# A change to a kernel

A Trainium2 kernel in raw Bass. Each change is traced through the code before it is run; then its result is given, and at the end why.

## The inputs

The reference program's inputs, by name, type and shape:

~~~text
x: float32 [3125, 128]
src: int32 [103125]
dst: int32 [103125]
L0_gnn_Wl1: float32 [128, 128]
L0_gnn_bl1: float32 [128]
L0_gnn_Wr1: float32 [128, 128]
L0_gnn_Wl2: float32 [128, 128]
L0_gnn_bl2: float32 [128]
L0_gnn_Wr2: float32 [128, 128]
L1_gnn_W_self: float32 [128, 128]
L1_gnn_b_self: float32 [128]
L1_gnn_W_neigh: float32 [128, 128]
L1_gnn_b_neigh: float32 [128]
L2_gnn_W_neigh1: float32 [128, 128]
L2_gnn_W_self1: float32 [128, 128]
L2_gnn_b_self1: float32 [128]
L2_gnn_W_neigh2: float32 [128, 128]
L2_gnn_W_self2: float32 [128, 128]
L2_gnn_b_self2: float32 [128]
L2_gnn_W_neigh3: float32 [128, 128]
L2_gnn_W_self3: float32 [128, 128]
L2_gnn_b_self3: float32 [128]
L3_gnn_Wq: float32 [128, 128]
L3_gnn_bq: float32 [128]
L3_gnn_Wk: float32 [128, 128]
L3_gnn_bk: float32 [128]
L3_gnn_Wv: float32 [128, 128]
L3_gnn_bv: float32 [128]
L3_gnn_Wo: float32 [128, 128]
L3_gnn_bo: float32 [128]
L3_gnn_gamma1: float32 [128]
L3_gnn_beta1: float32 [128]
L3_gnn_gamma2: float32 [128]
L3_gnn_beta2: float32 [128]
~~~

## The kernel

This version passes the check below. Parts that the changes do not touch are left out, as marked.

~~~python
from contextlib import ExitStack
import concourse.bass as bass
from concourse import mybir
F32 = mybir.dt.float32
BF16 = mybir.dt.bfloat16
I32 = mybir.dt.int32
ALU = mybir.AluOpType
ACT = mybir.ActivationFunctionType
AX = mybir.AxisListType
ENG = mybir.EngineType
P = 128
N = 3125
E = 103125
D = 128
H = 8
DH = D // H
NT = -(-N // P)
NP = NT * P
NA = 3136
# ... lines 20 to 25 left out
GC = 4
GS = 6
GE = GC * GS * P
DT = 7
DN = DT * P
SKIP = 56
E0 = SKIP * GC * P
STACK_AT = NT - H
NG = -(-(E - E0) // GE)
NS = -(-E // (GC * P)) - SKIP
LASTBASE = N - P
LOWEST = 0.006737946999085467
QW = 42
QE = 8 * P
QN = GE // QE
# ... lines 41 to 46 left out
PEELED = 5
# ... lines 48 to 51 left out
PARTS = 3
YW = PARTS * D
# ... lines 54 to 56 left out
S_IN = (1, 2, 3, 4, 5, 6)
# ... lines 58 to 68 left out
class Num:
    def __init__(self, c, k=None, m=2):
        self.c, self.k, self.m = c, k, m
    def __add__(self, n):
        return Num(self.c + n, self.k, self.m)
    def __sub__(self, n):
        return self + -n
    def value(self, scale=1):
        return self.c * scale if self.k is None else self.k * (self.m * scale) + self.c * scale
    def slot(self, n=2):
        return self.c % n
    def count(self, engine, sem, held=None):
        if self.c > 0:
            engine.wait_ge(sem, self.value())
            if held is not None:
                engine.sem_inc(held, 1)
    def landed(self, engine, sems, held=None):
        if self.c >= 0:
            n = len(sems)
            turn = (self.c // n + 1) * 16
            engine.wait_ge(sems[self.slot(n)], turn if self.k is None else self.k * (self.m // n * 16) + turn)
            if held is not None:
                engine.sem_inc(held, 1)
class Chain:
    def __init__(self, engine, sem):
        self.engine, self.sem, self.steps, self.turned = engine, sem, 0, 0
# ... lines 95 to 102 left out
    def step(self, ins):
        self.start(ins)
        self.settle()
# ... lines 106 to 113 left out
def over_tiles(chain, step, lag, peeled=PEELED):
    for dt in range(peeled):
        before = chain.steps
# ... lines 117 to 123 left out
def over_tiles_ending(chain, step, lag, peeled=PEELED):
    for dt in range(peeled):
        before = chain.steps
# ... lines 127 to 133 left out
def peeled(p):
    return PEELED_LAST if p == 6 else PEELED
def exists(dt, lag):
    assert lag < PEELED
# ... lines 138 to 141 left out
def nth(passes, p, dt):
    return dt + NT * passes.index(p)
# ... lines 144 to 146 left out
def program(nc, t):
    with ExitStack() as ctx:
# ... lines 149 to 152 left out
        v.s = [dram(f"self_term{i}", (NP, D)) for i in range(2)]
        v.x = [dram(f"residual{i}", (NP, D)) for i in range(3)]
        v.h = dram("attention_input", (NP, D))
        v.kv = dram("keys_values", (NP, 2 * D))
        v.query_parts = dram("query_parts", (NP, YW), BF16)
        v.kt = dram("key_parts_turned", (NT * PARTS * P, P), BF16)
        v.qt = dram("query_parts_turned", (PARTS * P, DN), BF16)
        v.dense_counts = dram("dense_counts", (NP, DN), BF16)
        v.rel_rows = dram("group_rel_rows", (NC * P,), BF16)
        v.rel_cols = dram("group_rel_cols", (P, NC))
        v.ident = ctx.enter_context(nc.sbuf_tensor("ident", [P, P], F32))
        v.y_table = dram("y_table", (NP, YW), BF16)
        v.q_table = dram("q_table", (NP, D))
        v.totals = dram("totals", (NP, TW))
        v.odd = ctx.enter_context(nc.sbuf_tensor("odd_edges", [1, 1], I32))
        v.bases = ctx.enter_context(nc.sbuf_tensor("group_bases", [1, LEAD + NG + 4], I32))
        v.first_index = ctx.enter_context(nc.sbuf_tensor("first_index", [P, (GS - 1) * GC], I32))
        v.lane = ctx.enter_context(nc.sbuf_tensor("lane_f", [P, 1], F32))
# ... lines 171 to 176 stand in the diff
        with nc.If(odd < 1):
            dense_layers(nc, t, v, counts)
            attention(nc, t, v, counts)
        with nc.Else():
            dense_layers(nc, t, v, counts, by_edge=True)
            attention_by_edge(nc, t, v, counts)
class Room:
    def __init__(self, whole, start=0):
        self.whole, self.at = whole, start
    def take(self, name, shape, dt=F32):
        size = 1
        for n in shape[1:]:
            size *= n
        units = size * (1 if dt == BF16 else 2)
        piece = self.whole[0:shape[0], self.at:self.at + units]
        self.at += units + -units % 16
        assert self.at <= NT * NA + D, name
        piece = piece if dt == BF16 else piece.bitcast(dt)
        names = "abcd"[:len(shape) - 1]
        return piece.rearrange(f"p ({' '.join(names)}) -> p {' '.join(names)}", **dict(zip(names[1:], shape[2:])))
def phase(nc, stack, tag="", clear=False):
    handles = []
    def sb(name, shape, dt=F32):
        return stack.enter_context(nc.sbuf_tensor(name + tag, shape, dt))
    def ps(name, n):
        return [stack.enter_context(nc.psum_tensor(f"{name}{i}{tag}", [P, 512], F32)) for i in range(n)]
    def sem(name):
        if not clear:
            return stack.enter_context(nc.semaphore(name + tag))
        handles.append(nc.alloc_semaphore(name + tag))
        return handles[-1]
# ... lines 208 to 213 left out
def build_counts(nc, t, v, counts):
# ... lines 215 to 217 left out
    with ExitStack() as ctx:
        sb, ps, sem = phase(nc, ctx, "_build", clear=True)
# ... lines 220 to 246 left out
        words, ends = counts[:, :].bitcast(F32), (0, 3584, 10752, 30208, (NT * NA + D) // 2)
# ... lines 248 to 263 left out
        cols = counts[:, 0:NT * NA].rearrange("p (t n) -> p t n", n=NA)
# ... lines 265 to 275 left out
        held = sem("held")
        block = ctx.enter_context(nc.Block())
# ... lines 278 to 302 left out
        def _(pool):
# ... lines 304 to 334 left out
            def differences(g):
# ... lines 336 to 338 left out
                nc.gpsimd.tensor_tensor(square[:, g.slot(), :, :].rearrange("p (h c) n -> p h c n", h=2)[:, :, 0:BY_POOL, :],
                                        place.unsqueeze(1).unsqueeze(1).to_broadcast([P, 2, BY_POOL, P]),
                                        lows.unsqueeze(3).to_broadcast([P, 2, BY_POOL, P]), ALU.subtract).then_inc(diff_ready, 1)
# ... lines 342 to 350 left out
        def _(dve):
# ... lines 352 to 355 left out
            nc.vector.scalar_tensor_tensor(start_i[:, :], start_f[:, :], float(NA - WP), start_f[:, :], ALU.min, ALU.min).then_inc(start_ready, 1)
# ... lines 357 to 360 left out
            nc.vector.tensor_tensor(col_rel[:, :], dst_cols[:, :], col_base[:, :], ALU.subtract).then_inc(rel_ready, 1)
# ... lines 362 to 366 left out
            nc.vector.tensor_tensor(row_rel[:, :, :], dst_rows[:, :, :], row_base[:, :].unsqueeze(2).to_broadcast([P, CR, P]),
                                    ALU.subtract).then_inc(rel_ready, 1)
            chain.step(nc.vector.tensor_tensor(gap[:, :], v.bases[:, LEAD + 1:LEAD + NG + 1], v.bases[:, LEAD:LEAD + NG], ALU.subtract))
# ... lines 370 to 372 left out
            chain.step(nc.vector.tensor_scalar(gap_flag[:, 2:3], base_row[:, LEAD + NG + 4:LEAD + NG + 5], float(DN), None, ALU.is_ge))
# ... lines 374 to 383 left out
            for n in range(2):
                chain.step(nc.vector.tensor_tensor(pairs[0][:, :, n:n + 1], pairs[1][:, :, n:n + 1], pairs[2][:, :, 0:1], ALU.subtract))
# ... lines 386 to 411 left out
            def turn(k, last=False, flag=False):
                for j in range(UB // GB):
# ... lines 414 to 418 left out
                    _, first = nc.values_load_multi_w_load_instructions(
                        pair_starts[:, :, bass.ds(k * (UB // 2) + j * (GB // 2), GB // 2), 0], engines=(ENG.DVE,), min_val=0,
                        max_val=NA - WP, skip_runtime_bounds_check_because="bounded above by the min, below by the node numbers")
                    for i in range(GB):
# ... lines 423 to 425 left out
                        window = cols[:, :, bass.ds(first[i % 2 * (GB // 2) + i // 2], WP)]
# ... lines 427 to 464 left out
            def step(g):
                two_squares(g + 1)
                one_hot(g)
                other_squares(g + 1)
# ... lines 469 to 500 left out
def dense_layers(nc, t, v, counts, by_edge=False):
    RING = 4
    with ExitStack() as ctx:
        sb, ps, sem = phase(nc, ctx, "_by_edge" if by_edge else "", clear=by_edge)
        def sems(name, n=2):
            return [sem(f"{name}{i}") for i in range(n)]
# ... lines 507 to 515 left out
        kT = y3[0][:, 11:13, 0:2 * D].bitcast(F32)
        kT_part = y3[0][:, 13:15, 0:YW].rearrange("p a (k n) -> p a k n", k=PARTS)
        kT_rest = y3[0][:, 15, 0:2 * D].bitcast(F32)
# ... lines 519 to 540 left out
        w_in, w_q = sems("w_in"), sem("wq_in")
        s_ld, s_st, q_st, h_st = (sems(n) for n in ("s_ld", "s_st", "q_st", "h_st"))
        x_ld, x_st = (sems(n, RING) for n in ("x_ld", "x_st"))
        consts = sem("pass_consts")
        z_ready, z_read, out_ready, ss_ready, power_ready = (
            sem(n) for n in ("z_ready", "z_read", "out_ready", "ss_ready", "power_ready"))
# ... lines 547 to 549 left out
        h_ready, t_done, hT_ready, d_done, ys_ready, y_ready, s_ready = (
            sem(n) for n in ("h_ready", "t_done", "hT_ready", "d_done", "ys_ready", "y_ready", "s_ready"))
        bias_summed, part_ready, qkv_ready = sem("bias_summed"), sem("part_ready"), sem("qkv_ready")
# ... lines 553 to 559 stand in the diff
        dve_steps, act_steps, pool_steps, sp_steps = (sem(n) for n in ("p_dve", "p_act", "p_pool", "p_sp"))
        held = sem("held")
        WEIGHTS = [("L0_gnn_Wl1", "L0_gnn_Wr1"), ("L0_gnn_Wl2", "L0_gnn_Wr2"), ("L1_gnn_W_neigh", "L1_gnn_W_self"),
                   ("L2_gnn_W_neigh1", "L2_gnn_W_self1"), ("L2_gnn_W_neigh2", "L2_gnn_W_self2"),
                   ("L2_gnn_W_neigh3", "L2_gnn_W_self3"), ("L3_gnn_Wk", "L3_gnn_Wv")]
        BIASES = [("L0_gnn_bl1",), ("L0_gnn_bl2",), ("L1_gnn_b_self", "L1_gnn_b_neigh"), ("L2_gnn_b_self1",),
                  ("L2_gnn_b_self2",), ("L2_gnn_b_self3",), ("L3_gnn_bk", "L3_gnn_bv")]
        loads = [16 * (2 + len(b)) for b in BIASES]
# ... lines 568 to 573 stand in the diff
        def sync_passes(sp, passes):
            def load_weights(p):
                for n, name in enumerate(WEIGHTS[p]):
# ... lines 577 to 579 left out
            def load(p, dt):
                n = nth(ALL, p, dt)
                if p:
                    k = nth(S_IN, p, dt)
                    (k - 1).count(sp, out_ready, held)
                    nth(ALL, p - 1, dt).landed(sp, s_st, held)
                    sp.dma_start(s_in[:, k.slot(), :], rows(v.s[(p - 1) % 2], dt)).then_inc(s_ld[k.slot()], 16)
                if p in X_IN:
                    (n - (RING - 1)).count(sp, h_ready, held)
                    if p:
                        (nth(X_OUT, p, dt) - RING).landed(sp, x_st, held)
                    if p > 2:
                        nth(X_OUT, {3: 2, 6: 3}[p], dt).landed(sp, x_st, held)
                    k = nth(X_IN, p, dt)
                    sp.dma_start(x_in[:, k.slot(RING), :], rows(X_SRC[p], dt)).then_inc(x_ld[k.slot(RING)], 16)
                if p and by_edge:
                    k = nth(S_IN, p, dt)
                    (k - 1).count(sp, z_ready, held)
                    sp.dma_start(z_in[:, k.slot(), 0:D], rows(v.totals, dt)[:, 0:D]).then_inc(z_ld[k.slot()], 16)
                    sp.dma_start(z_in[:, k.slot(), YW:YW + H], rows(v.totals, dt)[:, D:TW]).then_inc(z_ld[k.slot()], 16)
            def load_next(p, dt):
                if dt.k is None and dt.c >= NT - 1:
                    if dt.c == NT - 1 and p < 6 and not by_edge:
# ... lines 603 to 605 left out
            def store_x(p, dt):
                if p in X_OUT:
                    k = nth(X_OUT, p, dt)
                    (k + 1).count(sp, x_ready, held)
                    sp.dma_start(rows(v.x[X_OUT.index(p)], dt), x_in[:, nth(X_IN, p, dt).slot(RING), :]).then_inc(x_st[k.slot(RING)], 16)
# ... lines 611 to 615 left out
            def store(p, dt):
# ... lines 617 to 620 left out
                else:
                    (dt + 1).count(sp, qkv_ready, held)
                    sp.dma_start(rows(v.kv, dt), qkv[:, dt.slot(), 0:2 * D]).then_inc(s_st[n.slot()], 16)
                    if by_edge:
                        sp.dma_start(rows(v.q_table, dt), qkv[:, dt.slot(), 2 * D:3 * D]).then_inc(q_st[dt.slot()], 16)
            def store_queries(p, dt):
                n = nth(ALL, p, dt)
                if p == 6 and not by_edge:
                    (n + 1).count(sp, y_ready, held)
                    sp.dma_start(rows(v.query_parts, dt), q_part[:, dt.slot(), :]).then_inc(q_st[dt.slot()], 16)
            def store_keys(p, dt):
                if p == 6 and not by_edge:
                    (dt + 1).count(sp, kT_split, held)
                    sp.dma_start(v.kt[bass.ds(dt.value(PARTS * P), PARTS * P), :].rearrange("(k p) n -> p k n", p=P),
                                 kT_part[:, dt.slot(), :, :]).then_inc(kT_st[dt.slot()], 16)
                    if dt.k is None and dt.c < DT:
# ... lines 637 to 648 stand in the diff
                sp.wait_ge(z_zeroed, passes[0] + 1)
            if 0 in passes:
# ... lines 651 to 655 left out
            for p in passes:
                if p == 6:
                    sp.wait_ge(z_ready, NT * 5)
                    sp.dma_start(wq, t["L3_gnn_Wq"]).then_inc(w_q, 16)
                    sp.dma_start(bq, t["L3_gnn_bq"].partition_broadcast(P)).then_inc(w_q, 16)
                    if not by_edge:
# ... lines 662 to 665 left out
                if p == 4 and not by_edge:
                    sp.dma_start(v.dense_counts.rearrange("(t p) n -> p t n", p=P),
                                 counts[:, 0:NT * NA].rearrange("p (t n) -> p t n", n=NA)[:, :, 0:DN]).then_inc(dense_st, 16)
                if p == passes[0] and p:
                    load(p, Num(0))
                def step(dt):
                    first = dt.k is None and dt.c == 0
                    if not (p == 0 and dt.k is None and dt.c < 2):
                        load_next(p, dt)
                    if p and first:
                        sp.wait_ge(d_done, NT * p)
                        sp.wait_ge(s_ready, NT * p)
                        if p < 6:
                            load_weights(p + 1)
                    stage(lambda d: store_x(p, d), dt, LAG[p][0] + 1)
                    stage(lambda d: store_h(p, d), dt, LAG[p][1] + 1)
# ... lines 682 to 689 stand in the diff
            for sem_, n in ((s_st, nth(ALL, 6, Num(NT - 1))), (x_st, nth(X_OUT, 6, Num(NT - 1))), (h_st, Num(NT - 1)),
                            (q_st, Num(NT - 1))):
                for back in range(len(sem_)):
# ... lines 693 to 701 stand in the diff
            if 0 in passes:
                chain.step(nc.gpsimd.memset(y3[0][:, :, YW:YW + 2], 1.0))
# ... lines 704 to 707 left out
            if by_edge:
# ... lines 709 to 733 left out
            def self_term(p, dt):
# ... lines 735 to 737 left out
                (n + 1).count(pool, ys_ready)
                (n - 2).landed(pool, s_st)
# ... lines 740 to 746 stand in the diff
                    pool.sem_inc(held, 1)
                    chain.step(nc.gpsimd.tensor_scalar(parts[:, 1, :], kT_rest, 1.0, None, ALU.mult))
                    nc.gpsimd.tensor_tensor(parts[:, 2, :], kT_rest, parts[:, 1, :], ALU.subtract).then_inc(kT_split, 1)
                    (dt + 1).count(pool, kT_split)
                    if dt.k is None and dt.c < DT:
                        (dt + 1).count(pool, qT_part_ready)
                        parts = qT_part[:, dt.slot(), :, :]
                        nc.gpsimd.tensor_tensor(kT_rest, qT[:, dt.slot(), :], parts[:, 0, :], ALU.subtract).then_inc(qT_rest, 1)
                        pool.wait_ge(qT_rest, 2 * dt.c + 1)
                        nc.gpsimd.tensor_scalar(parts[:, 1, :], kT_rest, 1.0, None, ALU.mult).then_inc(qT_rest, 1)
                        pool.wait_ge(qT_rest, 2 * dt.c + 2)
                        nc.gpsimd.tensor_tensor(parts[:, 2, :], kT_rest, parts[:, 1, :], ALU.subtract).then_inc(qT_split, 1)
                        (dt + 1).count(pool, qT_split)
            for p in passes:
                if p:
                    weights_landed(pool, p)
                if p == 6 and not by_edge:
# ... lines 764 to 768 left out
                def step(dt):
                    new_x, norm, _, last = LAG[p]
                    if p < 6:
                        stage(lambda d: self_term(p, d), dt, last + 1)
                    stage(lambda d: h_norm(p, d), dt, norm)
                    stage(lambda d: deviation(p, d), dt, new_x)
                    stage(lambda d: sum_norm(p, d), dt, 0)
                    stage(lambda d: split_turned(p, d), dt, PEELED - 2)
                over_tiles(chain, step, PEELED - 2 if p == 6 else LAG[p][3] + 1, peeled(p))
        def tensor_passes(pe, passes):
            chain = pe_chain
            pe.wait_ge(consts, 1)
            def transpose(p, dt):
# ... lines 782 to 784 left out
                if p == 6 and not by_edge and dt.k is None and 2 <= dt.c < DT + 2:
                    (dt - 1).count(pe, qT_read)
                nc.tensor.transpose(t_bank[n.slot()][:, 0:P], h[:, n.slot(), :], v.ident[:, :]).then_inc(t_done, 1)
            def products(p, dt):
# ... lines 789 to 800 left out
                if p == 6:
                    ins = nc.tensor.matmul(out_[:, 2 * D:3 * D], hT[:, n.slot(), :], wq, start=True, stop=True)
                    if not by_edge:
# ... lines 804 to 807 left out
                        if dt.k is None and dt.c < DT:
# ... lines 809 to 811 left out
            def bank(p, dt):
                return z_bank[nth(S_IN, p, dt).slot(AHEAD)]
            def product(p, dt, source):
                width = YW + 1 if p == 1 else YW
                return nc.tensor.matmul(bank(p, dt)[:, 0:width], counts[:, bass.ds(dt.value(P) + source * NA, P)],
                                        y3[(p - 1) % 2][:, source, 0:width], start=source == 0, stop=source == NT - 1)
            def source_for_first_tiles(d):
                (d + 1).count(pe, y_ready)
                for n in range(AHEAD):
                    nc.tensor.matmul(z_bank[n][:, 0:YW + 1], counts[:, bass.ds(d.value(NA) + n * P, P)],
# ... lines 822 to 825 left out
            def begin(p, number):
                for i in range(begun_products[p], min(begun_products[p] + number, AHEAD * EARLY)):
                    source, n = (i, 0) if i < EARLY else divmod(i - EARLY, AHEAD - 1)
                    n += i >= EARLY
                    if source == 0:
                        (nth(S_IN, p, Num(n)) - (AHEAD - 1)).count(pe, z_read)
# ... lines 832 to 836 left out
            def finish_first_pass(first):
                for source in range(first, NT):
                    pe.wait_ge(y_ready, source + 1)
                    for n in range(AHEAD):
                        ins = product(1, Num(n), source)
                        if source == NT - 1:
                            ins.then_inc(z_ready, 1)
            def neighbour_sum(p, dt):
                k = nth(S_IN, p, dt)
                begun = dt.k is None and dt.c < AHEAD
                if by_edge:
# ... lines 848 to 851 left out
                    nc.tensor.matmul(bank(p, dt)[:, 0:width], v.ident[:, :], z_in[:, k.slot(), 0:width],
                                     start=True, stop=True).then_inc(z_ready, 1)
# ... lines 854 to 859 left out
                first = begun_sources[p][dt.c] if begun else 0
                if first == 0:
                    (k - (AHEAD - 1)).count(pe, z_read)
                for source in range(first, NT):
# ... lines 864 to 866 left out
                    if source == NT - 1:
                        ins.then_inc(z_ready, 1)
# ... lines 869 to 875 left out
                    if source == max(first, LATE_TURN if begun else 0, TURN_AT[p][0]):
                        stage(lambda d: transpose(p, d), dt, TURNED[p])
                    if source == (NT - 1 if begun else max(first + 4, TURN_AT[p][1])):
                        stage(lambda d: products(p, d), dt, TURNED[p])
            for p in passes:
                weights_landed(pe, p)
                def step(dt):
                    if p and (dt.k is not None or dt.c < NT):
                        neighbour_sum(p, dt)
                        return
                    filling = dt.k is None and NT <= dt.c and 0 < p < 6 and not by_edge
                    if filling and dt.c == NT:
                        begin(p + 1, FILL[p][0])
                    stage(lambda d: transpose(p, d), dt, TURNED[p])
                    if filling:
                        begin(p + 1, FILL[p][1])
                    stage(lambda d: products(p, d), dt, TURNED[p])
                    if filling:
                        begin(p + 1, FILL[p][2])
                    if p == 0 and not by_edge:
                        stage(source_for_first_tiles, dt, PEELED - 1)
                if p == 1 and not by_edge:
                    finish_first_pass(NT + TURNED[0] - PEELED + 1)
                over_tiles(chain, step, TURNED[p], peeled(p))
        def scalar_passes(act, passes):
            chain = act_chain
            act.wait_ge(consts, 1)
            if 0 in passes and not by_edge:
# ... lines 904 to 920 left out
            def query_part(p, dt):
                if p == 6:
                    (dt + 1).count(act, qkv_ready)
                    if by_edge:
                        nth(ALL, p, dt - 1).count(act, y_ready)
                    else:
                        (dt - 2).landed(act, q_st)
                    nc.scalar.activation(q_part[:, dt.slot(), 0:D], qkv[:, dt.slot(), 2 * D:3 * D], ACT.Copy,
                                         scale=float(DH) ** -0.5).then_inc(part_ready, 1)
            def turned_parts(p, dt):
                if p == 6 and not by_edge:
# ... lines 932 to 935 left out
                    (dt - 1).count(act, kT_split)
                    (dt - 2).landed(act, kT_st)
                    nc.scalar.activation(kT[:, dt.slot(), :], d_bank[n.slot()][:, 3 * D:4 * D], ACT.Identity,
                                         bias=bk_col).then_inc(kT_read, 1)
                    turn_query = dt.k is None and dt.c < DT
                    if turn_query:
                        (dt - 1).count(act, qT_split)
                        (dt - 2).landed(act, qT_st)
# ... lines 944 to 946 left out
                    nc.scalar.activation(kT_part[:, dt.slot(), 0, :], kT[:, dt.slot(), :], ACT.Copy).then_inc(kT_part_ready, 1)
# ... lines 948 to 950 left out
            def sum_squares(p, dt):
                n = nth(ALL, p, dt)
                if p in NORMED:
                    k = nth(S_IN, p, dt)
# ... lines 955 to 962 left out
            def next_h(p, dt):
                n = nth(ALL, p, dt)
                (n - 1).count(act, t_done)
                if p == 6:
                    (dt - 2).landed(act, h_st)
# ... lines 968 to 973 left out
                if p in (4, 5):
                    (nth(S_IN, p, dt) + 1).count(act, out_ready)
# ... lines 976 to 1001 left out
                def step(dt):
                    new_x, norm, log, last = LAG[p]
                    if p in (0, 1, 6):
                        stage(lambda d: turned(p, d), dt, TURNED[p])
                    stage(lambda d: log_map(p, d), dt, log)
                    if norm:
                        stage(lambda d: next_h(p, d), dt, norm)
                    stage(lambda d: tanh(p, d), dt, new_x)
                    if p not in (0, 1, 6):
                        stage(lambda d: turned(p, d), dt, TURNED[p])
                    stage(lambda d: second(p, d), dt, last)
                    stage(lambda d: sum_squares(p, d), dt, 0)
                    stage(lambda d: logs(p, d), dt, norm)
                    if p == 6:
                        stage(lambda d: query_part(p, d), dt, last + 2)
                        stage(lambda d: turned_parts(p, d), dt, last + 2)
                    if not norm:
                        stage(lambda d: next_h(p, d), dt, norm)
                over_tiles(chain, step, LAG[p][3] + 2 * (p == 6), peeled(p))
        def vector_passes(dve, passes):
# ... lines 1022 to 1024 left out
            def new_out(p, dt):
                n = nth(ALL, p, dt)
                this = out[:, n.slot(), :]
                if p:
                    k = nth(S_IN, p, dt)
                    z = z_bank[k.slot(AHEAD)]
                    k.count(dve, out_ready)
                    (k + 1).count(dve, z_ready)
# ... lines 1033 to 1039 left out
                    k.landed(dve, s_ld)
# ... lines 1041 to 1044 left out
            def new_x(p, dt):
# ... lines 1046 to 1051 left out
                if p:
# ... lines 1053 to 1060 left out
                    if p == 6:
                        (nth(S_IN, p, dt) + 1).count(dve, out_ready)
                    k.landed(dve, x_ld)
# ... lines 1064 to 1068 left out
                else:
                    k.landed(dve, x_ld)
# ... lines 1071 to 1086 left out
            def log_factor(p, dt):
                n = nth(ALL, p, dt)
                if p == 2:
                    (nth(SCALED, p, dt) + 1).count(dve, fn_ready)
                    chain.step(nc.vector.tensor_tensor(col(n, LOG1), col(n, LOG1), col(n, LOG2), ALU.subtract))
                    nc.vector.tensor_scalar(col(n, FAC), col(n, LOG1), 0.5, col(n, RMAX), ALU.mult, ALU.mult).then_inc(fac_ready, 1)
            def second(p, dt):
                n = nth(ALL, p, dt)
                nth(ALL, p, dt).count(dve, y_ready)
                if p < 6:
                    part = [y3[p % 2][:, bass.ds(dt.value(), 1), i * D:i * D + D].rearrange("p a d -> p (a d)") for i in range(PARTS)]
                    (n + 1).count(dve, ys_ready)
                    chain.step(nc.vector.tensor_tensor(rest[:, :], ys[:, n.slot(), 0:D], part[0], ALU.subtract))
                else:
                    part = [q_part[:, dt.slot(), i * D:i * D + D] for i in range(PARTS)]
                    (dt + 1).count(dve, part_ready)
                    chain.step(nc.vector.scalar_tensor_tensor(rest[:, :], qkv[:, dt.slot(), 2 * D:3 * D], float(DH) ** -0.5, part[0],
                                                              ALU.mult, ALU.subtract))
                chain.step(nc.vector.tensor_copy(part[1], rest[:, :]))
                nc.vector.tensor_tensor(part[2], rest[:, :], part[1], ALU.subtract).then_inc(y_ready, 1)
            def biased(p, dt):
                n = nth(ALL, p, dt)
                (n + 1).count(dve, d_done)
                (n - 2).landed(dve, s_st)
                if by_edge:
                    (dt - 2).landed(dve, q_st)
                chain.step(nc.vector.tensor_tensor(qkv[:, dt.slot(), 0:2 * D], d_bank[n.slot()][:, 0:2 * D], bias[p % 2][:, :], ALU.add))
                nc.vector.tensor_tensor(qkv[:, dt.slot(), 2 * D:3 * D], d_bank[n.slot()][:, 2 * D:3 * D], bq, ALU.add).then_inc(qkv_ready, 1)
            def input_step(dt):
                last = LAG[0][3] + 1
                if exists(dt, 0):
                    dt.landed(dve, x_ld)
                    seen = chain.start(nc.vector.bn_stats(stat[:, dt.slot(RING), BN], x_in[:, dt.slot(RING), :]))
                if exists(dt, last):
                    split = dt - last
                    parts = [y3[0][:, bass.ds(split.value(), 1), i * D:i * D + D].rearrange("p a d -> p (a d)") for i in range(PARTS)]
                    split.count(dve, y_ready)
                    (split + 1).count(dve, ys_ready)
                    left = chain.start(nc.vector.tensor_tensor(rest[:, :], ys[:, split.slot(), 0:D], parts[0], ALU.subtract))
# ... lines 1126 to 1129 left out
                if exists(dt, last):
                    chain.wait(left)
                    second_part = chain.start(nc.vector.tensor_copy(parts[1], rest[:, :]))
                stage(lambda d: norm_bias(0, d), dt, LAG[0][1])
# ... lines 1134 to 1139 stand in the diff
                    dve.wait_ge(w_q, 32)
                def step(dt):
                    if p == 0:
                        input_step(dt)
                        return
                    x, norm, log, last = LAG[p]
                    stage(lambda d: log_factor(p, d), dt, log)
                    if norm > x:
                        stage(lambda d: norm_bias(p, d), dt, norm)
                    if x:
                        stage(lambda d: new_x(p, d), dt, x)
                    stage(lambda d: new_out(p, d), dt, 0)
                    stage(lambda d: log_argument(p, d), dt, norm)
                    if not x:
                        stage(lambda d: new_x(p, d), dt, x)
# ... lines 1155 to 1160 stand in the diff
                block.sync(lambda sp: sync_passes(sp, passes))
                block.gpsimd(lambda pool: pool_passes(pool, passes))
# ... lines 1163 to 1165 left out
        if not by_edge:
            run(ALL)
            return
        for p in ALL:
            if p:
                sum_by_edge(nc, t, v, counts, z_bank[0], y3[(p - 1) % 2], f"_{p}")
            run((p,))
def attention(nc, t, v, counts):
    RG = GS
# ... lines 1175 to 1185 left out
    WIDE_TILES, SIDE = GC, DN - GC * P
    LAST_AT = GS * NG + 1
    BATCHES = ((0, 4), (4, DT))
    GATHER_PART, SUMS_AT = PARTS * DH, GS * (NT + 1) - 4
    PR = 8
    WIDE = GC * P
    BN, MV, LOG, RSTD = slice(0, 6), slice(6, 8), 8, 9
    TILES_AT = SUMS_AT + 2
    with ExitStack() as ctx:
        room = Room(counts)
        holes = [Room(counts, (STACK_AT + n) * NA + DN) for n in range(H)]
        sb, ps, sem = phase(nc, ctx)
        rows_kv = room.take("rows_kv", [P, RG, GC, 2 * D])
        rel_wide = room.take("rel_wide", [P, 2, GE], BF16)
        node_of_edge = room.take("spread", [P, 2, GE], BF16)
        pick = room.take("pick", [P, MR, GC, P])
# ... lines 1202 to 1210 left out
        key_stack = holes[0].take("key_stack", [P, 2, H, P], BF16)
        query_stack = v.query_stack
# ... lines 1213 to 1215 left out
        tile_counts = room.take("tile_counts", [P, 2, DN], BF16)
        weighted = [holes[1 + n // 2].take("weighted", [P, WIDE]) for n in range(PR)]
        room_below = holes[6].take("room_below", [P, 2, WIDE])
        head_sums = [holes[5].take("head_sums", [P, WIDE]) for n in range(2)]
        tile_total = room.take("tile_total", [P, DT, TW])
        n2T_all = room.take("n2T_all", [P, 4, D])
        late_holes = [Room(counts, (STACK_AT + n) * NA + DN) for n in (0, 6, 1, 2)]
        h_all, x_all, h1_all, h2_all = ([all_tiles[:, a:b, :] for a, b in BATCHES]
                                        for all_tiles in [hole.take("tiles", [P, DT, D]) for hole in late_holes])
        assert room.at <= STACK_AT * NA
        key_rows = v.kt.rearrange("(r h) n -> r (h n)", h=H)
        src_cols = sb("a_src", [P, NC], I32)
        rel_cols = sb("a_rel", [P, NC])
        index = sb("a_index", [P, RG, GC], I32)
# ... lines 1230 to 1235 left out
        stat, tile_stat = sb("a_stat", [P, 2, 12]), sb("a_tile_stat", [P, DT, 12])
# ... lines 1237 to 1264 left out
        held = sem("a_held")
# ... lines 1266 to 1270 left out
        block = ctx.enter_context(nc.Block())
# ... lines 1272 to 1304 left out
        def over_steps(step, chain=None, per_turn=0):
# ... lines 1306 to 1318 left out
        def _(sp):
            sp.dma_start(first_wide[:, :], t["group_first"][0:LEAD + NG + 4].partition_broadcast(P)).then_inc(first_ld, 16)
            def bases(pair, k=None):
# ... lines 1322 to 1325 left out
                first = pair * 2 * QN + QN if k is None else k * (2 * QN) + (pair * 2 * QN + QN)
                _, query_regs = nc.values_load_multi_w_load_instructions(
                    v.query_bases[0:1, bass.ds(first, 2 * QN)], engines=(ENG.SP,), min_val=0, max_val=QLAST,
# ... lines 1329 to 1343 left out
            def load_tile(g):
# ... lines 1345 to 1348 left out
                for first in range(0, P, GATHER_PART):
                    last = min(first + GATHER_PART, P)
                    sp.dma_start(key_stack[first:last, n, :, :].rearrange("p h n -> p (h n)"),
                                 rows_now[0:last - first, :]).then_inc(tile_ld[n], 16)
# ... lines 1353 to 1380 left out
            load_wide(Num(0))
            _, first_bases = nc.values_load_multi_w_load_instructions(
                v.query_bases[0:1, 0:QN], engines=(ENG.SP,), min_val=0, max_val=QLAST,
# ... lines 1384 to 1389 stand in the diff
            turn(Num(0), regs, 0)
            sp.dma_start(wo[:, :], t["L3_gnn_Wo"]).then_inc(w_ld, 16)
# ... lines 1392 to 1421 left out
        def _(pool):
            def step(s, g, j):
                if sub(s):
                    (s - (RG - 2)).count(pool, index_ready, held)
                    (s - (RG - 1)).count(pool, msg_done, held)
                    (s - (LEAD_OF_GATHERS - 1)).count(pool, prod_done, held)
                    preloaded = s.k is None and s.c < RG - 1
                    for c in range(GC):
                        column = v.first_index[:, s.c * GC + c:s.c * GC + c + 1] if preloaded else index[:, j, c:c + 1]
                        nc.gpsimd.indirect_dma_start(rows_kv[:, j, c, :], None, v.kv,
                                                     bass.IndirectOffsetOnAxis(column, 0)).then_inc(gathered[j], 16)
                    if s.k is None and s.c == 0:
                        nc.gpsimd.iota(iota[:, :].bitcast(I32), [[1, P]], base=0, channel_multiplier=0).then_inc(iota_ready, 1)
                        pool.wait_ge(iota_ready, 1)
                        nc.gpsimd.tensor_copy(iota[:, :], iota[:, :].bitcast(I32)).then_inc(iota_ready, 1)
# ... lines 1437 to 1441 left out
        def _(act):
            chain = Chain(act, act_steps)
            nc.scalar.preload_act_table_set("natural_log_exp_and_others")
            def stage_index(s, j):
                nc.scalar.activation(index[:, j, :], src_cols[:, bass.ds((s + SKIP).value(GC), GC)], ACT.Copy).then_inc(index_ready, 1)
            act.wait_ge(consts, 6)
            def square(s, g, j):
                if j == 0:
                    g.landed(act, wide_ld)
# ... lines 1451 to 1480 left out
            def step(s, g, j):
# ... lines 1482 to 1511 left out
                if s.k is None and s.c == SUMS_AT + 1:
                    act.wait_ge(sums_turned, 1)
                    for i in range(DT):
# ... lines 1515 to 1517 left out
                        alone = tile_bank(DT)[:, i * HC:i * HC + HC]
# ... lines 1519 to 1559 left out
        def _(pe):
# ... lines 1561 to 1573 left out
            def value(g, h):
# ... lines 1575 to 1589 left out
                elif h % H == ALONE:
                    for n in range(nodes(h) // P):
                        ins = nc.tensor.matmul(value_bank[1][:, SIDE:WIDE], placed(ALONE, h // H * WIDE_TILES + n),
                                               weighted[u.slot(PR)][:, n * P:n * P + P], start=False, stop=last and n == DT - WIDE_TILES - 1 and h > H)
# ... lines 1594 to 1889 left out
def add_by_edge(nc, t, v, sb, stack, tag, bank, table=None):
    attend = table is None
    _, _, sem = phase(nc, stack, f"_ge{tag}", clear=True)
# ... lines 1893 to 1899 left out
    index = sb("index", [P, 2], I32)
# ... lines 1901 to 1903 left out
    same, before = sb("same", [P, P], dt), sb("before", [P, P])
    dup, count = sb("dup", [P, 1]), sb("count", [P, 1])
# ... lines 1906 to 1909 left out
    cols_in, consts, low_ready, zeroed, tables_ready, landed, row_in, staged = (sem(n) for n in ("cols_in", "consts", "low_ready", "zeroed", "tables_ready", "landed", "row_in", "staged"))
    got, clip_ready, exp_ready, msg_ready = (sem(n) for n in ("got", "clip", "exp", "msg"))
    summed, new_ready, dve_steps, pool_steps, held = (sem(n) for n in ("summed", "new", "dve", "pool", "held"))
# ... lines 1913 to 1917 left out
    def chunk_before(engine, k):
        if not isinstance(k, int):
            engine.wait_ge(landed, k * 16)
    with nc.Block() as block:
        @block.sync
        def _(sp):
# ... lines 1924 to 1936 left out
            sp.wait_ge(landed, NCE * 16)
        @block.gpsimd
        def _(pool):
# ... lines 1940 to 1946 left out
            def chunk(k):
                pool.wait_ge(staged, k + 1)
                pool.sem_inc(held, 1)
                nc.gpsimd.indirect_dma_start(rows_in[:, :], None, v.kv if attend else v.y_table,
                                             bass.IndirectOffsetOnAxis(index[:, 0:1], 0)).then_inc(got, 16)
                nc.gpsimd.indirect_dma_start(old[:, :], None, v.totals, bass.IndirectOffsetOnAxis(index[:, 1:2], 0)).then_inc(got, 16)
                if attend:
                    nc.gpsimd.indirect_dma_start(q_rows[:, :], None, v.q_table,
                                                 bass.IndirectOffsetOnAxis(index[:, 1:2], 0)).then_inc(got, 16)
                pool.wait_ge(new_ready, k + 1)
                pool.sem_inc(held, 1)
                nc.gpsimd.indirect_dma_start(v.totals, bass.IndirectOffsetOnAxis(target[:, :], 0), new[:, :], None,
                                             bounds_check=NP - 1, oob_is_err=False).then_inc(landed, 16)
            over_chunks(pool, chunk)
        @block.scalar
        def _(act):
            act.wait_ge(cols_in, 32)
            act.wait_ge(low_ready, 1)
            def chunk(k):
                chunk_before(act, k)
                nc.scalar.activation(index[:, 0:1], src_cols[:, bass.ds(k, 1)], ACT.Copy).then_inc(held, 1)
                nc.scalar.activation(index[:, 1:2], low_cols[:, bass.ds(k, 1)], ACT.Copy).then_inc(staged, 1)
# ... lines 1969 to 2063 left out
def finish(nc, t, v, sums, tag=""):
    with ExitStack() as ctx:
        sb, ps, sem = phase(nc, ctx, tag)
        RING = 4
        FIRST, SECOND, LAST = 1, 2, 4
        def sems(name):
            return [sem(f"{name}{i}") for i in range(RING)]
# ... lines 2071 to 2087 left out
        h_ld, x_ld, st = sems("f_h_ld"), sems("f_x_ld"), sems("f_st")
# ... lines 2089 to 2093 left out
        held = sem("f_held")
# ... lines 2095 to 2109 left out
            def step(dt):
                stage(load_h, dt, 0)
                stage(load_x, dt, 1)
                stage(store, dt, LAST)
# ... lines 2114 to 2142 left out
            def step(dt):
                stage(deviation(0), dt, FIRST)
                stage(scale, dt, SECOND + 1)
                stage(result, dt, LAST)
                stage(deviation(1), dt, SECOND)
# ... lines 2148 to 2166 left out
            def step(dt):
                stage(transpose_values, dt, 0)
                stage(transpose_normed, dt, SECOND + 1)
                stage(product, dt, SECOND + 1)
# ... lines 2171 to 2181 left out
            def step(dt):
                stage(relu, dt, LAST)
                stage(copy, dt, SECOND + 1)
            over_tiles(Chain(act, act_steps), step, LAST)
        @block.vector
        def _(dve):
            chain = Chain(dve, dve_steps)
            dve.wait_ge(w_in, 16 * 6)
            def step(dt):
                values, first, second, third, last = (dt - lag for lag in range(5))
# ... lines 2192 to 2290 left out
~~~

## The check

Each version is built for the chip and then run in the instruction-level simulator with its race detector on. The run must end, and the outputs must be finite and agree with the reference within bounds. A version can fail by a data race, a semaphore race, a deadlock, NaN or inf, wrong values, a read of memory that it has not written, or a refusal by the build. The simulator fills memory that was never written with NaN and refuses most reads of bytes that still belong to an earlier tile. The race detector takes semaphore waits and drains, with what follows from them, as order. Queue order serves between TensorE's matmuls and transposes, except in the row-tile case below; on another engine it does not order a compute instruction's write after an earlier compute instruction's read, whatever the distance. It also counts as data races, when nothing orders them, two engines on one PSUM bank and 32-partition quadrant, reads included; two matmuls from different row tiles of one tiling mode into one bank and quadrant; and two Pool instructions in which different Q7 cores both read or both write the same 16 partitions, the cores being counted from each operand's start partition. A wait on an engine's compute instruction covers its earlier compute instructions. Most reads of SBUF or PSUM bytes last written under another tensor's name are refused, padding included.

## Change 1, to the kernel above

~~~diff
--- before.py
+++ after.py
@@ -171,6 +171,7 @@
         v.query_bases = ctx.enter_context(nc.sbuf_tensor("query_bases", [1, QN * (NG + 3)], I32))
         counts = ctx.enter_context(nc.sbuf_tensor("counts", [P, NT * NA + D], BF16))
         v.query_stack = counts[:, STACK_AT * NA:NT * NA].rearrange("p (h n) -> p h n", n=NA)[:, :, 0:DN]
+        v.kT_st = [ctx.enter_context(nc.semaphore(f"keys_turned_st{i}")) for i in range(2)]
         build_counts(nc, t, v, counts)
         odd = nc.values_load(v.odd[0:1, 0:1], min_val=0, max_val=1,
                              skip_runtime_bounds_check_because="a maximum of comparisons")
@@ -553,7 +554,8 @@
         w_turned, bq_ready, dense_st = sem("w_turned"), sem("bq_scaled"), sem("dense_counts_st")
         kT_read, kT_part_ready, kT_split, qT_read, qT_part_ready, qT_split = (
             sem(n) for n in ("kT_read", "kT_part", "kT_split", "qT_read", "qT_part", "qT_split"))
-        kT_st, qT_st, qT_rest, stack_ld = sems("kT_st"), sems("qT_st"), sem("qT_rest"), sem("stack_ld")
+        kT_st = v.kT_st
+        qT_st, qT_rest, stack_ld = sems("qT_st"), sem("qT_rest"), sem("stack_ld")
         query_rows_turned = v.qt.rearrange("(r h) n -> r h n", h=H)
         z_ld, z_zeroed = (sems("z_ld"), sem("z_zeroed")) if by_edge else (None, None)
         z_in = counts[:, 0:4 * (YW + H)].bitcast(F32).rearrange("p (a n) -> p a n", a=2)
@@ -568,6 +570,7 @@
         def weights_landed(engine, p):
             engine.wait_ge(w_in[p % 2], sum(loads[p % 2:p + 1:2]))
         X_SRC = {0: t["x"], 2: t["x"], 3: v.x[0], 6: v.x[1]}
+        SPLIT_BY_DVE = 3
         sp_chain, pool_chain, pe_chain, act_chain, dve_chain = (
             Chain(e, m) for e, m in ((nc.sync, sp_steps), (nc.gpsimd, pool_steps), (nc.tensor, sp_steps),
                                      (nc.scalar, act_steps), (nc.vector, dve_steps)))
@@ -637,12 +640,14 @@
                         (dt + 1).count(sp, qT_split, held)
                         sp.dma_start(v.qt[:, dt.c * P:dt.c * P + P].rearrange("(k p) n -> p k n", p=P),
                                      qT_part[:, dt.slot(), :, :]).then_inc(qT_st[dt.slot()], 16)
-            def load_stack():
-                sp.wait_ge(dense_st, 16)
-                (nth(S_IN, 6, Num(DT - 1)) + 1).count(sp, z_ready)
-                for d in range(DT - 2, DT):
-                    Num(d).landed(sp, qT_st)
-                for b in range(H):
+            STACK_STEPS = (DT + PEELED - 2, DT + PEELED - 1, DT + PEELED, NT - 2)
+            def load_stack(first):
+                if first == 0:
+                    sp.wait_ge(dense_st, 16)
+                    (nth(S_IN, 6, Num(DT - 1)) + 1).count(sp, z_ready)
+                    for d in range(DT - 2, DT):
+                        Num(d).landed(sp, qT_st)
+                for b in range(first, first + 2):
                     part = b // PARTS
                     sp.dma_start(v.query_stack[b * DH:b * DH + DH, :, :], query_rows_turned[part * DH:part * DH + DH, :, :]).then_inc(stack_ld, 16)
             if by_edge:
@@ -682,8 +687,8 @@
                     stage(lambda d: store(p, d), dt, min(LAG[p][3] + 2, PEELED - 1))
                     stage(lambda d: store_queries(p, d), dt, PEELED - 1)
                     stage(lambda d: store_keys(p, d), dt, PEELED - 1)
-                    if p == 6 and not by_edge and dt.k is None and dt.c == DT + PEELED:
-                        load_stack()
+                    if p == 6 and not by_edge and dt.k is None and dt.c in STACK_STEPS:
+                        load_stack(2 * STACK_STEPS.index(dt.c))
                 over_tiles_ending(sp_chain, step, PEELED - 1 if p == 6 else min(LAG[p][3] + 2, PEELED - 1), peeled(p))
             if 6 not in passes:
                 return
@@ -693,9 +698,6 @@
                     (n - back).landed(sp, sem_, held)
             if by_edge:
                 return
-            for sem_, n in ((kT_st, Num(NT - 1)), (qT_st, Num(DT - 1))):
-                for back in range(len(sem_)):
-                    (n - back).landed(sp, sem_, held)
             sp.wait_ge(stack_ld, 16 * H)
         def pool_passes(pool, passes):
             chain = pool_chain
@@ -740,7 +742,7 @@
                 nc.gpsimd.tensor_tensor(s_out[:, n.slot(), 0:D], ys[:, n.slot(), D:2 * D], bias[p % 2][:, 0:D],
                                         ALU.add).then_inc(s_ready, 1)
             def split_turned(p, dt):
-                if p == 6 and not by_edge:
+                if p == 6 and not by_edge and (dt.k is not None or dt.c < NT - SPLIT_BY_DVE):
                     (dt + 1).count(pool, kT_part_ready)
                     parts = kT_part[:, dt.slot(), :, :]
                     chain.step(nc.gpsimd.tensor_tensor(kT_rest, kT[:, dt.slot(), :], parts[:, 0, :], ALU.subtract))
@@ -1134,6 +1136,14 @@
                 if exists(dt, last):
                     chain.wait(second_part)
                     nc.vector.tensor_tensor(parts[2], rest[:, :], parts[1], ALU.subtract).then_inc(y_ready, 1)
+            def split_turned(d):
+                dve.wait_ge(kT_split, d)
+                dve.wait_ge(kT_part_ready, d + 1)
+                parts = kT_part[:, d % 2, :, :]
+                chain.step(nc.vector.tensor_tensor(kT_rest, kT[:, d % 2, :], parts[:, 0, :], ALU.subtract))
+                chain.step(nc.vector.tensor_copy(parts[:, 1, :], kT_rest))
+                nc.vector.tensor_tensor(parts[:, 2, :], kT_rest, parts[:, 1, :], ALU.subtract).then_inc(kT_split, 1)
+                dve.wait_ge(kT_split, d + 1)
             for p in passes:
                 if p == 6:
                     weights_landed(dve, p)
@@ -1155,6 +1165,8 @@
                     stage(lambda d: second(p, d), dt, last + 1 + 2 * (p == 6))
                     if p == 6:
                         stage(lambda d: biased(p, d), dt, last + 1)
+                    if p == 6 and not by_edge and dt.k is None and dt.c - 4 >= NT - SPLIT_BY_DVE:
+                        split_turned(dt.c - 4)
                 over_tiles(chain, step, LAG[p][3] + 1 + 2 * (p == 6), peeled(p))
         def run(passes):
             with nc.Block() as block:
@@ -1384,6 +1396,8 @@
                 skip_runtime_bounds_check_because="bounded above by the min, below by the node numbers")
             load_queries(Num(0), first_bases)
             sp.dma_start(rel_cols[:, SKIP * GC:NC], v.rel_cols[:, SKIP * GC:NC]).then_inc(cols_ld, 16)
+            for back in range(2):
+                Num(NT - 1 - back).landed(sp, v.kT_st)
             load_tile(Num(0))
             sp.dma_start(src_cols[:, SKIP * GC:NC], t["src_cols"][:, SKIP * GC:NC]).then_inc(src_ld, 16)
             regs = bases(0)
~~~

### Trace

1. Hunks in order.
   - `v.kT_st`: two semaphores made in `program` before `build_counts`.
   - `kT_st = v.kT_st` in `dense_layers`.
   - `SPLIT_BY_DVE = 3`.
   - `load_stack(first)`: two of the eight loads per call, at `STACK_STEPS`.
   - The call site: `dt.c in STACK_STEPS`.
   - The closing waits on `kT_st` and `qT_st` removed.
   - Pool's `split_turned` limited to tiles below 22.
   - New Vector `split_turned(d)` on `kT`, `kT_part`, `kT_rest` and `kT_split`.
   - Its call at `dt.c - 4 >= 22`.
   - In `attention`, waits on `v.kT_st` before `load_tile(Num(0))`.

2. Constants. NT = ceil(3125/128) = 25, DT = 7, PEELED = 5, DN = 896. STACK_STEPS = (10, 11, 12, 23). The three Vector tiles are 22, 23 and 24.

3. Scope of `v.kT_st`. Both semaphores live in the outer ExitStack, so no later phase takes their numbers while stores are in flight. Stores of tiles 0, 2, ..., 24 go to slot 0: 13 × 16 = 208. Tiles 1, ..., 23 go to slot 1: 12 × 16 = 192. In `attention`, `Num(24).landed` waits for (24//2+1)·16 = 208 on slot 0, and `Num(23).landed` for (23//2+1)·16 = 192 on slot 1. Both are the full totals. The Trainium skill's DMA page says only the full count means all data landed; these waits satisfy that. The act waits `(dt - 2).landed(act, kT_st)` bound each slot to one store in flight. The else branch never touches the pair.

4. Does `load_stack` read query parts too early? At dt = 10, `store_keys` has lag PEELED-1 = 4, so d = 6, which is below DT, and its `qT_st` store is issued earlier in the same step. `load_stack(0)` then waits for `Num(5)` and `Num(6)`: slot 1 at 48, slot 0 at 64. These are the last stores of v.qt, so the loads see complete data. `first` = 2, 4 and 6 follow on the same SP stream and inherit the waits.

5. Are the destination bytes of `v.query_stack` free at dt = 10? They are columns 0:896 of sources 17..24 in `counts`. Pass 6 reads those columns for tiles 0..6, since `dt.value(P) + source * NA` stays below 896. The wait `(nth(S_IN, 6, Num(DT - 1)) + 1).count(sp, z_ready)` is 5·25+7 = 132, which covers tile 6's last matmul. `dense_st` covers the dense copy's read. Moving the wait from step 12 to step 10 cannot stall the products of tile 6, because stores through tile 6 are already issued and later steps' inputs serve later tiles.

6. Is step 23 unrolled on SP? Otherwise `stack_ld` reaches 96 and `sp.wait_ge(stack_ld, 16 * H)` hangs. The body of `over_tiles_ending` is left out. `load_next` needs a literal `dt.c >= NT - 1`, so tile 24 must be unrolled. Counts on four-slot rings use `self.m // n * 16`, which needs a turn of at least four tiles. The last turn containing 24 then contains 21..24, so 23 has `k is None`. Steps 10 to 12 are unrolled too, as the old code fired at literal 12. The total is 4 × 2 × 16 = 128.

7. The Pool/Vector handover. Pool's lag is PEELED-2 = 3, so d = 22 falls at dt = 25, in the tail where `k` is None; the limit takes effect exactly there. Pool leaves `kT_split` at 22. Vector's d = 22 waits `kT_split >= 22`, hence after Pool's final subtract has read `kT_rest`. It waits `kT_part_ready >= 23`, hence after ScalarE wrote `kT` and part 0 of slot 0. Can both engines' increments meet one wait ambiguously? Vector's first increment comes after its wait for all 22 of Pool's, so the order is total.

8. The old store of slot 0 (tile 20) against Vector's write of parts 1 and 2. ScalarE did `(dt - 2).landed(act, kT_st)` before `kT_part_ready`, and Vector waits on that increment. Ordered. Between Vector steps, `chain.step` settles both the `kT_rest` subtract and the copy. The final `dve.wait_ge(kT_split, d + 1)` orders the next tile's overwrite of `kT_rest`. The copy to bf16 gives the value of Pool's multiply by 1.0. Operands are SBUF from partition 0, legal on VectorE.

9. Deadlock in the tail. Vector's step 26 needs kT part 22, from ScalarE step 25 if `last` is 1; that needs `kT_split >= 21`, `qkv_ready >= 23` and stores of tile 20 from SP step 24. None needs Vector step 26. For tile 24, ScalarE needs `kT_split >= 23` and the stores of tile 22. Vector finishes `second(22)`, `biased(24)` and split 22 in that order in step 26, so both can be met. Step 28 takes tile 24 with parts from ScalarE step 27. The Vector tail must reach 28, which needs LAG[6][3] + 3 = 4. LAG is left out; `lag < PEELED` bounds it above, and Pool's splitting at lag 3 matching ScalarE's `last + 2` points to 1.

10. The removed block. The `qT_st` waits for 6 and 5 are the ones `load_stack(0)` makes. The `kT_st` waits guarded two things. The first is the DRAM read of `v.kt` by `load_tile`, issued by SP after the new waits; closed.

11. The second is SBUF: the last stores read `kT_part`, which is `y3[0][:, 13:15, ...]`, and they may still be in flight after the block. `attention` allocates its `sb` tensors over freed space. Before the new waits SP issues `first_wide`, `load_wide`, first queries and `rel_cols`, and other engines do not wait on `kT_st` at all. Pieces taken from `counts` cannot overlap `y3`. Whether an `a_...` tensor written early lies on tiles 13 and 14 of `y3[0]` depends on allocation lines left out, so no overlap can be shown. This stays the open exposure.

12. Weighing. The handover, the stack loads and the DRAM order close on printed waits. The riskiest access is the late `kT_part` store outliving its block. Its DRAM side is closed by `Num(NT - 1 - back).landed(sp, v.kT_st)`; its SBUF side is unproven either way. The forecast is a pass, with a data race as the main alternative.

Verdict before the run: it passes the check (chance of passing: 62 in 100).

### Result

The version failed with a data race.

~~~text
RaceCondition: Single-core race (core 0)
WRITE(counts) without proper synchronization with prior op READ(counts) which is PE instruction #4958, but this WRITE is only synchronized with PE instructions through #4937. The current op is SDMA packets on HWDGE queue of SP (qSPDynamicHW) engines 0,1,2,3,4,5,6,7,8,9,10,11,12,13,14,15 (#616 on engine 0).
Prior Instruction I-10140 :  PE Matmult out=[dt.float32@z_bank1_set:[[512, 128], [1, 384]]] in=[dt.bfloat16@y_parts1_set+6144:[[9600, 128], [1, 384]], dt.bfloat16@counts_set:R[PE_tmp_10138][[78528, 128], [1, 128]]] start_tensor_calc=False stop_tensor_calc=False tile_size=(128, 128) tile_position=(0, 0) 
Current Instruction I-3111 :  SP DMACopy out=[dt.bfloat16@counts_set+7592000:[[78528, 16], [3136, 8], [1, 896]]] in=[dt.bfloat16@query_parts_turned_set+229376:[[896, 128], [1, 1], [1, 896]]] queue=qSPDynamicHW mode=Copy oob_is_err=True cce_op=AluOpType.bypass single_packet=False ant_dge_precooked=False  update:S[stack_ld]+=16
~~~

## Trying a fix

The written access starts at `counts` element 7592000 = 96·78528 + 17·3136: partition 96, source 17, hence b = 6, the first load of `load_stack(6)` at SP step 23. The PE read uses `y_parts1_set+6144` with 6144/384 = 16, so source 16. Its columns start at `dt.value(P)`; for tile 24 they run 3072 to 3199, past NA = 3136, into columns 0 to 63 of source 17, which belong to `query_stack`. The wait in `load_stack` covers only z_ready 132, tile 6. Step 23 in `STACK_STEPS` therefore lets the write meet tile 24's matmuls. The old issue at step 12 likely preceded later loads whose awaited completions ordered the stack before tile 24. A repair must issue all eight by step 12; waiting at step 23 for tile 24's products could stall SP.

~~~diff
--- before.py
+++ after.py
@@ -641,5 +641,5 @@
                         sp.dma_start(v.qt[:, dt.c * P:dt.c * P + P].rearrange("(k p) n -> p k n", p=P),
                                      qT_part[:, dt.slot(), :, :]).then_inc(qT_st[dt.slot()], 16)
-            STACK_STEPS = (DT + PEELED - 2, DT + PEELED - 1, DT + PEELED, NT - 2)
+            STACK_STEPS = (DT + PEELED - 2, DT + PEELED - 1, DT + PEELED)
             def load_stack(first):
                 if first == 0:
@@ -648,5 +648,5 @@
                     for d in range(DT - 2, DT):
                         Num(d).landed(sp, qT_st)
-                for b in range(first, first + 2):
+                for b in range(first, H if first == 4 else first + 2):
                     part = b // PARTS
                     sp.dma_start(v.query_stack[b * DH:b * DH + DH, :, :], query_rows_turned[part * DH:part * DH + DH, :, :]).then_inc(stack_ld, 16)
~~~

Steps 10, 11 and 12 now issue 2, 2 and 4 loads, so `stack_ld` still reaches 128 and no stack write starts later than in the passing kernel. The waits at step 10 are unchanged, and the failed run got past them. Tile 24 again reads finite query parts into padding rows only. The remaining risk is a fault hidden behind this one: a late `kT_part` store outliving its block, or the new Vector split. Chance of passing: 76 in 100.

The patched version passed the check.

The run confirms that order returns once all eight stack loads are issued by step 12; the patched version was not run on a chip. It gives up the last pair's place at step 23, so step 12 issues four. That the old order came from later loads stays likely, resting on left-out lines. "A repair must issue all eight by step 12" is too strong: after the closing `s_st` waits the last pair would be ordered too.

## Why change 1 failed

The rule comes from the message: a DMA write to `counts` needs order after an earlier PE read of the same bytes. Before the change all eight loads left SP at step 12, and that kernel passed. Issue at step 12 does not by itself put the writes before tile 24's read, since no printed PE wait names `stack_ld`; that order rests on left-out lines.

On a chip, likely only the checker objects (not run): the shared columns feed output rows 3136 to 3199, past N = 3125, and already hold a neighbour block's counts or finite query parts.

The trace in hindsight. Step 5 went wrong. It said that pass 6 reads the stack's columns only for tiles 0 to 6, "since `dt.value(P) + source * NA` stays below 896". That assumed each tile stays inside its own block. NT·P = 3200 against NA = 3136, both computable from the constants, shows that it does not; the extra D columns at the end of `counts` hint at the same spill.

The change puts the last pair of loads at step 23. Step 6 asked only whether that step is unrolled, not what PE reads then.

Step 12's claim that the stack loads close on printed waits is therefore false. The `kT_part` exposure of step 11 is unchanged in the patched version, and its run reported nothing there.

To carry over. When a DMA into a strided buffer is moved, recompute the last tile's read range against the block stride, since tiles rounded up to 128 can reach into the next block. Then check the order for every reader that the new issue time can meet.
